# A change to a kernel

A Trainium2 kernel in raw Bass. Each change is traced through the code before it is run; then its result is given, and at the end why.

## The inputs

From the reference program:

~~~python
kernel_name = 'mk_decoder_preln_d1_seqx_r4_af1ab0'
~~~

The reference program's inputs, by name, type and shape:

~~~text
x: float32 [2, 512, 1024]
ctx_4096: float32 [2, 1024, 1024]
L0_attn_w_qkv: float32 [1536, 1024]
L0_attn_b_qkv: float32 [1536]
L0_attn_w_o: float32 [1024, 1024]
L0_attn_b_o: float32 [1024]
L0_xattn_x1_scale: float32 [1]
L0_xattn_x1_zp: float32 [1]
L0_xattn_x2_scale: float32 [1]
L0_xattn_x2_zp: float32 [1]
L0_ffn_W_org: float32 [1024, 1024]
L0_ffn_lora_down: float32 [8, 1024, 64]
L0_ffn_lora_up: float32 [8, 64, 1024]
L0_ffn_lora_keys: float32 [8, 128]
L0_ffn_Wq: float32 [128, 1024]
~~~

## The kernel

This version passes the check below. Parts that the changes do not touch are left out, as marked.

~~~python
from contextlib import ExitStack
from concourse import mybir
F32 = mybir.dt.float32
F32R = mybir.dt.float32r
BF16 = mybir.dt.bfloat16
I32 = mybir.dt.int32
ALU = mybir.AluOpType
ACT = mybir.ActivationFunctionType
AX_X = mybir.AxisListType.X
P = 128
B, S, D = 2, 512, 1024
HD = 32
NH, NKV = 32, 8
GROUP = NH // NKV
NT = S // P
KD = D // P
VW = NKV * HD
NW = 512
NN = D // NW
E, RANK = 8, 64
ER = E * RANK
KR = ER // P
KCTX = 1024 // P
EPS = 1e-5
SCALE = HD ** -0.5
ROUTE_SCALE = 128 ** -0.5
MASKED = -1e20
HIGHEST = 3e38
RSQRT_SEED = float(0x5F3759DF)
ROUND = 12582912.0
HALF_RANGE = 128.0
W_SLOTS = 8
TAIL_W_SLOTS = 3
STAGE_SLOTS = 4
TAIL_STAGE_SLOTS = 4
P_SLOTS = 4
ROPE_SLOTS = 4
LATE_ROPES = 4
PROBT_SLOTS = 6
MAX_SLOTS = 8
GROUPS = B * NKV
UNITS = GROUPS * NT * GROUP
ROPES = B * (NKV + 2)
ROUTE_OPS = 7
WEIGH_AT = 4
TERMS = 3
SPLIT_LAG = 4
SUM_AFTER = 1
class Gemm:
    def __init__(self, kind, b, nb, tiles, kts, width, per):
        self.kind, self.b, self.nb, self.tiles = kind, b, nb, tiles
        self.kts, self.width, self.per = kts, width, per
        self.first_piece = 0
    def piece(self, k):
        return self.first_piece + k // self.per
class Plan:
    STEP_US = {"q": 0.69, "k": 0.69, "v": 0.37, "cross": 0.23}
    UNIT_US = 0.62
    LEAD = 14
    TILES = list(range(NT))
    CROSS_ORDER = [(0, 0), (0, 1), (0, 2), (1, 0), (1, 1), (1, 2), (0, 3), (1, 3)]
    CORRECT_ORDER = CROSS_ORDER
    def __init__(self):
        self.gemms, self.pieces, self.steps, self.tiles = [], [], [], []
        self.last_step, self.tile_no = {}, {}
        v = self.add("v", 0, 0, self.TILES, KD, VW, 2)
        ks = [self.add("k", 0, c, self.TILES, KD, P, 4) for c in range(2)]
        for t in range(NT):
            for g in [v] + ks:
                self.add_tile(g, t)
        self.token_steps = len(self.steps) // NT
        for g in range(NKV):
            self.whole("q", 0, g, [0], KD, S, 4)
        self.whole("k", 1, 0, [0], KD, S, 4)
        self.whole("v", 1, 0, self.TILES, KD, VW, 2)
        self.whole("k", 1, 1, [0], KD, S, 4)
        for g in range(NKV):
            self.whole("q", 1, g, [0], KD, S, 4)
        self.out(0)
        self.cross(0)
        self.base(0)
        self.whole("down", 0, 0, self.TILES, KD, ER, 1)
        self.out(1)
        self.tail_piece = len(self.pieces)
        self.whole("up", 0, 0, self.TILES, KR, NW, 1)
        self.cross(1)
        self.whole("up", 0, 1, self.TILES, KR, NW, 1)
        self.base(1)
        self.whole("down", 1, 0, self.TILES, KD, ER, 1)
        for nb in range(NN):
            self.whole("up", 1, nb, self.TILES, KR, NW, 1)
        self.by = {(g.kind, g.b, g.nb): g for g in self.gemms}
        self.first_step = {}
        for s, (g, n, k) in enumerate(self.steps):
            self.first_step.setdefault((g.kind, g.b, g.nb), s)
            self.last_step[g.kind, g.b, g.nb, n] = s
            p = self.pieces[g.piece(k)]
            p["first"] = min(p["first"], s)
            p["last"] = s
        self.ropes = [("k", 0, 0), ("k", 0, 1)] + [("q", 0, g) for g in range(NKV)]
        self.ropes += [("k", 1, 0), ("k", 1, 1)] + [("q", 1, g) for g in range(NKV)]
        self.rope_no = {key: m for m, key in enumerate(self.ropes)}
        self.cut()
        self.place()
    def add(self, kind, b, nb, tiles, kts, width, per):
        g = Gemm(kind, b, nb, tiles, kts, width, per)
        g.first_piece = len(self.pieces)
        for k in range(0, kts, per):
            self.pieces.append({"kind": kind, "b": b, "nb": nb, "k": k // per, "first": 1 << 30, "last": 0})
        self.gemms.append(g)
        return g
    def add_tile(self, g, n):
        if not (g.kind == "k" and g.b == 0):
            self.tile_no[g.kind, g.b, g.nb, n] = len(self.tiles)
            self.tiles.append((g, n))
        for k in range(g.kts):
            self.steps.append((g, n, k))
    def whole(self, *what):
        g = self.add(*what)
        for n in g.tiles:
            self.add_tile(g, n)
    def out(self, b):
        for nb in range(NN):
            self.whole("out", b, nb, self.TILES, KD, NW, 1)
    def cross(self, b):
        halves = [self.add("cross", b, nb, self.TILES, KCTX, NW, 1) for nb in range(NN)]
        for nb, n in self.CROSS_ORDER:
            self.add_tile(halves[nb], n)
    def base(self, b):
        for nb in range(NN):
            self.whole("base", b, nb, self.TILES, KD, NW, 1)
    def us(self, s):
        return self.STEP_US.get(self.steps[s][0].kind, 0.69)
    FIRST_UNIT = ("q", 0, 4)
    STRETCHES = [(("out", 0, 0), 137), (("cross", 0, 0), 46), (None, 4), (("base", 0, 0), 20), (None, 4),
                 (("down", 0, 0), 45)]
    def cut(self):
        self.slots, self.at = [], []
        now = 14.0
        for t in range(NT):
            self.slots.append((self.token_steps * t, self.token_steps * (t + 1)))
            self.at.append(now)
            now += 7.0
        for s in range(self.token_steps * NT, self.first_step[self.FIRST_UNIT]):
            self.slots.append((s, s + 1))
            self.at.append(now)
            now += self.us(s)
        self.first_unit_slot = len(self.slots)
        s, u = self.first_step[self.FIRST_UNIT], 0
        for end, units in self.STRETCHES:
            stop = s if end is None else self.first_step[end]
            total = sum(self.us(x) for x in range(s, stop))
            done = 0.0
            for v in range(units):
                s0 = s
                while s < stop and done + self.us(s) / 2 < total * (v + 1) / units:
                    done += self.us(s)
                    s += 1
                self.slots.append((s0, s))
                self.at.append(now)
                now += self.UNIT_US + sum(self.us(x) for x in range(s0, s))
            assert s == stop
            u += units
        assert u == UNITS
        for s in range(s, len(self.steps)):
            self.slots.append((s, s + 1))
            self.at.append(now)
            now += self.us(s)
        self.slot_of = {}
        for j, (a, b) in enumerate(self.slots):
            for s in range(a, b):
                self.slot_of[s] = j
    def after(self, j, us):
        t = self.at[j] + us
        while j < len(self.slots) - 1 and self.at[j] < t:
            j += 1
        return j
    def place(self):
        self.w_slot, self.w_before, self.stage_slot, self.stage_before = [], [], [], []
        self.ready_slot, self.fetch_slot = [], []
        held, at, ring, last = {}, 0, W_SLOTS, 0
        raw_held = {}
        for p, piece in enumerate(self.pieces):
            if p == self.tail_piece:
                ring = W_SLOTS + TAIL_W_SLOTS
            if piece["kind"] == "cross" and piece["nb"] == 1:
                slot = self.w_slot[p - KCTX]
            else:
                slot, at = at % ring, at % ring + 1
            halves = ("hi", "lo") if piece["kind"] != "cross" else (("hi",) if piece["nb"] == 0 else ("lo",))
            before = sorted({held[slot, h] for h in halves if (slot, h) in held})
            for h in halves:
                held[slot, h] = p
            self.w_slot.append(slot)
            self.w_before.append(before)
            free = max([self.slot_of[self.pieces[q]["last"]] + 1 for q in before] + [0])
            if slot >= W_SLOTS:
                free = max(free, self.first_unit_slot + UNITS + 6)
            wanted = self.slot_of[max(0, piece["first"] - self.LEAD)]
            last = max(last, free, wanted)
            self.ready_slot.append(last)
            stages = STAGE_SLOTS if p < self.tail_piece else STAGE_SLOTS + TAIL_STAGE_SLOTS
            raw = p % stages if p < self.tail_piece else (p - self.tail_piece + STAGE_SLOTS) % stages
            q = raw_held.get(raw)
            raw_held[raw] = p
            self.stage_slot.append(raw)
            self.stage_before.append(q)
            self.fetch_slot.append(0 if q is None else self.ready_slot[q] + 1)
        self.norm_slot = {}
        for t in range(NT):
            self.norm_slot[1, 1, t] = NT // 2 + t // 2
            for b in range(B):
                self.norm_slot[2, b, t] = self.slot_of[self.last_step["out", b, 1, t]]
                self.norm_slot[3, b, t] = self.slot_of[self.last_step["cross", b, 1, max(t, SUM_AFTER)]]
def count(engines, upto, engine):
    return sum(e == engine for e in engines[:upto + 1])
class Once:
    def __init__(self, engine):
        self.engine, self.seen = engine, {}
    def wait_ge(self, semaphore, value):
        if self.seen.get(semaphore.name, 0) < value:
            self.seen[semaphore.name] = value
            self.engine.wait_ge(semaphore, value)
def decoder_layer(nc, x, ctx_kv, w_qk, w_v, b_qk, b_v, w_o, b_o, w_org, lora_down, lora_up, keys, w_q,
                  quant, rope, ident, ident_b, mask_b, out):
    plan = Plan()
    with ExitStack() as stack:
        def sb(name, shape, dt=F32):
            return stack.enter_context(nc.sbuf_tensor(name, shape, dt))
        def bank(name):
            return stack.enter_context(nc.psum_tensor(name, [P, 512], F32))
        def sem(name):
            return stack.enter_context(nc.semaphore(name))
        act_t = [sb(f"act_t{i}", [P, 2, KD, S], F32R) for i in range(3)]
        NORM_T, ATTN_T, FFN_T, LORA_T = (0, 2), (1, 0), (1, 0), (2, 1)
        def quantised_t(b, k):
            return act_t[1][:, 0, k, :] if b == 0 else act_t[2][:, k // 4, 4 + k % 4, :]
# ... lines 238 to 283 left out
        rope_dram = nc.dram_tensor("rope_dram", [ROPES, P * S], F32, kind="Internal").ap()
# ... lines 285 to 296 left out
        def slot_hi(p, a, b):
            low = plan.pieces[p]["kind"] == "cross" and plan.pieces[p]["nb"] == 1
            return w_spaces[plan.w_slot[p]][1 if low else 0][:, a:b]
        def slot_lo(p, a, b):
            return w_spaces[plan.w_slot[p]][1][:, a:b]
        def raw_of(p):
            return stage_spaces[plan.stage_slot[p]]
# ... lines 304 to 319 left out
        def rope_space(m):
            if m >= ROPES - LATE_ROPES:
                return {"raw": rope_tmp[:, ROPE_SLOTS + 2 + m % 2, :], "sin": xnorm[:, 1, 0:S], "swap": xnorm[:, 1, S:2 * S]}
            return {"raw": rope_tmp[:, m % ROPE_SLOTS, :], "sin": rope_tmp[:, ROPE_SLOTS + m % 2, :],
                    "swap": rope_tmp[:, ROPE_SLOTS + 2 + m % 2, :]}
# ... lines 325 to 387 left out
        g_xbias = sem("g_xbias")
        kinds = [p["kind"] for p in plan.pieces]
        piece_on = []
        early = [p for p, piece in enumerate(plan.pieces) if (piece["kind"], piece["b"]) == ("q", 0) and piece["nb"] < 4
                 or piece["kind"] == "out" and p % 2]
        for p, kind in enumerate(kinds):
            if kind == "cross":
                piece_on.append("scalar" if p % 2 else "vector")
            elif p < 8 and p % 2 or p in early:
                piece_on.append("vector")
            else:
                piece_on.append("gpsimd")
        probt_on = ["vector" if u % 2 else "scalar" for u in range(UNITS)]
        tile_on = ["scalar" if g.kind in ("q", "k") else "vector" for g, _ in plan.tiles]
        def piece_done(p):
            engine = piece_on[p]
            return {"scalar": a_piece, "vector": v_piece, "gpsimd": g_piece}[engine], count(piece_on, p, engine)
        def probt_done(u):
            engine = probt_on[u]
            return {"scalar": a_probt, "vector": v_probt}[engine], count(probt_on, u, engine)
        def tile_done(no):
            if tile_on[no] == "scalar":
                return a_evac, 2 + count(tile_on, no, "scalar")
            return v_evac, count(tile_on, no, "vector")
        def tile_whole(kind, b, nb, n):
            return t_step, plan.last_step[kind, b, nb, n] + 1
        def evacuated(kind, b, nb, n):
            return tile_done(plan.tile_no[kind, b, nb, n])
        def rounded(p):
            return kinds[:p + 1].count("cross")
        def norm_no(which, b, t):
            return {(1, 0): 0, (1, 1): 4, (2, 0): 8, (3, 0): 12, (2, 1): 16, (3, 1): 20}[which, b] + t
        def turned_no(which, b, t, half):
            return {(1, 0): 0, (1, 1): 8, (2, 0): 16, (3, 0): 24, (2, 1): 32, (3, 1): 40}[which, b] + 2 * t + half
        def low_no(which, b, t, half):
            return {(1, 0): 0, (1, 1): 8, (3, 0): 16, (3, 1): 24}[which, b] + 2 * t + half
        def sums_no(b, t, half):
            return 8 * b + 2 * t + half
        def corrected(b, nb, t):
            return v_corr, NT * NN * b + plan.CORRECT_ORDER.index((nb, t)) + 1
        def unit(u):
            return u // (NT * GROUP), u // GROUP % NT, u % GROUP
        def last_unit(gi):
            return NT * GROUP * (gi + 1) - 1
        def roped(m):
            return d_roped[m % ROPE_SLOTS], 16 * (m // ROPE_SLOTS + 1)
        def ends_at(u, lag):
            v = u - lag
            if 0 <= v < UNITS and v % (NT * GROUP) == NT * GROUP - 1:
                yield v // (NT * GROUP)
        first_unit = plan.first_unit_slot
        norm_at, chain_at, apply_at, xt_at, low_at, qs_at, q8_at = {}, {}, {}, {}, {}, {}, {}
        for (which, b, t), j in sorted(plan.norm_slot.items(), key=lambda item: item[1]):
            shared = first_unit <= j < first_unit + UNITS
            def later(at, us, slots):
                return at + slots if first_unit <= at < first_unit + UNITS else plan.after(at, us)
            j += 1 if which > 1 and shared else 0
            while j in norm_at and which > 1:
                j += 1
            norm_at.setdefault(j, []).append((which, b, t, 0))
            j += 1 if shared else 0
            norm_at.setdefault(j, []).append((which, b, t, 1))
            chain_at.setdefault(j, []).append((which, b, t))
            a = NT - 1 + t if which == 1 else later(j, 2.5, 2)
            while a in apply_at:
                a += 1
            apply_at[a] = (which, b, t)
            if which == 2:
                qs_at[later(a, 0.0, 1)] = (b, t)
                q8_at[later(a, 1.6, 2)] = (b, t)
                turn = later(a, 3.5, 4)
            else:
                turn = NT + 2 + 8 * t if which == 1 else later(a, 1.2, 2)
            turn = max([turn] + [at + 2 for at in xt_at])
            second = turn + 4 if which == 1 else later(turn, 2.0, 2)
            for half, at in enumerate((turn, second)):
                xt_at[at] = (which, b, t, half)
                low_at[at + (1 if first_unit <= at < first_unit + UNITS else 0)] = (which, b, t, half)
        turn_evac_at, rope_mult_at, rope_add_at, rope_out_at = {}, {}, {}, {}
        for m, (kind, b, nb) in enumerate(plan.ropes):
            g = plan.by[kind, b, nb]
            j = plan.slot_of[plan.last_step[kind, b, nb, g.tiles[-1]]] + 1
            turn_evac_at.setdefault(j, []).append(m)
            rope_mult_at.setdefault(plan.after(j, 0.5), []).append(m)
            rope_add_at.setdefault(plan.after(j, 5.5), []).append(m)
            rope_out_at.setdefault(plan.after(j, 7.0), []).append(m)
        x_again_at = {}
        for t in range(NT):
            last_job = ROPES - 1 if t == NT - 1 else ROPES - LATE_ROPES - 1
            x_again_at.setdefault(next(j for j, ms in rope_out_at.items() if last_job in ms) + 2, []).append(t)
        bias_at = {max(j for j, ts in x_again_at.items() if t in ts) + 4 + 2 * t: t for t in range(NT)}
        swap_at = {j + 1: ms for j, ms in rope_mult_at.items()}
        load_at = {}
        for gi in range(GROUPS):
            for i in range(NT):
                early = first_unit + NT * GROUP * (gi - 2) + GROUP * (i + 1) + 1 + SPLIT_LAG + 2
                load_at.setdefault(max(early, 0) if gi > 1 else 0, []).append((gi, i))
        split_at = {}
        for gi in range(1, GROUPS):
            for i in range(NT):
                split_at[first_unit + NT * GROUP * (gi - 1) + GROUP * (i + 1) + 1 + SPLIT_LAG] = (gi, i)
        def sync_program(engine):
            e = Once(engine)
            def load_x(b, t):
                engine.dma_start(residual[b][:, t, :], x[b, t * P:(t + 1) * P, :]).then_inc(d_x[t], 16)
            def load_second(t):
                engine.dma_start(x_second[:, t, :], x[1, t * P:(t + 1) * P, :]).then_inc(d_xb[t], 16)
            def fetch(p):
                q = plan.stage_before[p]
                if q is not None:
                    e.wait_ge(*piece_done(q))
                elif plan.stage_slot[p] >= STAGE_SLOTS:
                    e.wait_ge(t_pv, GROUPS * NT)
                engine.dma_start(raw_of(p), source_of(p)).then_inc(d_stage[plan.stage_slot[p]], 16)
            def load_output_bias(b):
                if b:
                    e.wait_ge(t_xt, turned_no(3, 0, NT - 1, 1) + 1)
                engine.dma_start(xnorm[:, 0, :], b_o.to_broadcast([P, D])).then_inc(d_bo, 16)
            def swap(m):
                r = rope_space(m)
                e.wait_ge(g_rope, 2 * m + 2)
                if m > ROPES - LATE_ROPES:
                    e.wait_ge(g_add, m)
                engine.dma_start(r["swap"][0:P // 2, :], r["sin"][P // 2:P, :]).then_inc(d_swap[m % 2], 16)
                engine.dma_start(r["swap"][P // 2:P, :], r["sin"][0:P // 2, :]).then_inc(d_swap[m % 2], 16)
            def put_roped(m):
                e.wait_ge(g_add, m + 1)
                raw = rope_space(m)["raw"]
                if plan.ropes[m][0] == "k":
                    dst, src = rope_dram[m].rearrange("(p c) -> p c", p=P), raw
                else:
                    dst, src = rope_dram[m].rearrange("(i p c) -> p i c", i=NT, p=P), raw.rearrange("p (i c) -> p i c", i=NT)
                engine.dma_start(dst, src).then_inc(d_roped[m % ROPE_SLOTS], 16)
            def load_keys(gi):
                b, g = divmod(gi, NKV)
                m = plan.rope_no["k", b, g // GROUP]
                if gi:
                    e.wait_ge(v_klo, gi)
                    e.wait_ge(a_khi, gi)
                e.wait_ge(*roped(m))
                rows = rope_dram[m].rearrange("(r h c) -> h r c", r=HD, h=GROUP)[g % GROUP]
                engine.dma_start(k_stage[:, :], rows.unsqueeze(0).to_broadcast([TERMS, HD, S])).then_inc(d_kstage, 16)
            def load_queries(gi, i):
                m = plan.rope_no["q", gi // NKV, gi % NKV]
                if gi:
                    e.wait_ge(v_qlo, NT * (gi - 1) + i + 1)
                    e.wait_ge(a_qhi, NT * (gi - 1) + i + 1)
                e.wait_ge(*roped(m))
                rows = rope_dram[m].rearrange("(i r w) -> i r w", i=NT, r=HD)[i]
                engine.dma_start(q_stage[:, i, :], rows.unsqueeze(0).to_broadcast([TERMS, HD, GROUP * P])).then_inc(d_qstage[i], 16)
# ... lines 538 to 562 left out
            for j, (first, end) in enumerate(plan.slots):
                while fetched < len(plan.pieces) and plan.fetch_slot[fetched] <= j:
                    fetch(fetched)
                    fetched += 1
# ... lines 567 to 597 left out
        def store(engine, e, b, t, nb):
            e.wait_ge(*evacuated("up", b, nb, t))
            engine.dma_start(out[b, t * P:(t + 1) * P, nb * NW:(nb + 1) * NW],
                             residual[b][:, t, nb * NW:(nb + 1) * NW]).then_inc(d_out[t][nb], 16)
        def own_banks(which, b):
            return (which, b) in ((1, 0), (1, 1), (2, 1), (3, 1))
        def tensor_program(engine):
            e = Once(engine)
            misc_free = []
            def take_misc():
                for semaphore, value in misc_free:
                    e.wait_ge(semaphore, value)
                misc_free.clear()
            def turn_tokens(which, b, t, half):
# ... lines 612 to 631 left out
                elif which == 2:
                    e.wait_ge(*probt_done(UNITS - 2 + half))
                src = xnorm[:, t % 2, :] if which > 1 else x_second[:, t, :] if b else xres[:, t, :]
                wide, unit_m = psum[:, :], ident_sb[:, :]
                if which == 2:
                    src, wide, unit_m = src.bitcast(BF16), psum[:, :].bitcast(BF16)[:, 0:4 * P], identb_sb[:, :]
                for c in range(4):
                    k = 4 * half + c
                    last = engine.transpose(wide[:, c * P:(c + 1) * P], src[:, k * P:(k + 1) * P], unit_m)
                last.then_inc(t_xt, 1)
                if not own:
                    misc_free.append((a_xt, turned_no(which, b, t, half) + 1) if which == 2 else
                                     (v_xt, low_no(which, b, t, half) + 1))
            def score(u):
                gi, i, h = unit(u)
                length = (i + 1) * P
                e.wait_ge(v_klo, gi + 1)
                e.wait_ge(v_qlo, NT * gi + i + 1)
                if u >= 2:
                    e.wait_ge(v_max, u - 1)
                else:
                    e.wait_ge(a_evac, u + 1)
                engine.matmul(score_bank[u % 2][:, 0:length], q_stack[0:TERMS * HD, i, h * P:(h + 1) * P],
                              k_stack[0:TERMS * HD, gi % 2, 0:length], start=True, stop=True).then_inc(t_score, 1)
            def turn_probabilities(u):
                i = unit(u)[1]
                dst = probt_bank[u % 2]
                e.wait_ge(a_exp, u + 1)
                if u >= 2:
                    e.wait_ge(*probt_done(u - 2))
                else:
                    e.wait_ge(v_xt, low_no(1, 1, NT - 1, u % 2) + 1)
                for c in range(i + 1):
                    last = engine.transpose(dst[:, c * P:(c + 1) * P], prob[:, u % P_SLOTS, c * P:(c + 1) * P],
                                            ident_sb[:, :])
                last.then_inc(t_turned, 1)
            def values(w):
                gi, i = divmod(w, NT)
# ... lines 670 to 676 left out
                for c in range(i + 1):
                    for h in range(GROUP):
                        last = engine.matmul(
                            pv_bank[h * HD:(h + 1) * HD, i * P:(i + 1) * P], values_sb[:, b, c, g * HD:(g + 1) * HD],
                            prob_t[:, (u + h) % PROBT_SLOTS, c * P:(c + 1) * P], start=(c == 0), stop=(c == i))
                last.then_inc(t_pv, 1)
            def turn_inverse(gi):
                e.wait_ge(a_wide, gi + 1)
                take_misc()
                for i in range(NT):
                    last = engine.transpose(misc_bank[:, i * P:(i + 1) * P],
                                            inv_wide[:, i, :, :].rearrange("p h d -> p (h d)"), ident_sb[:, :])
                last.then_inc(t_inv, 1)
                misc_free.append((a_inv, gi + 1))
            def multiply_keys():
                e.wait_ge(d_keys, 32)
                take_misc()
                for k in range(KD):
                    last = engine.matmul(misc_bank[:, k * E:(k + 1) * E], wq_raw[:, k * P:(k + 1) * P], keys_sb[:, :],
                                         start=True, stop=True)
                last.then_inc(t_keys, 1)
                misc_free.append((v_keys, 1))
            def weigh(b):
                e.wait_ge(v_route, ROUTE_OPS * b + 2)
                e.wait_ge(v_keys, 1)
                take_misc()
                for k in range(KD):
                    last = engine.matmul(misc_bank[:, 0:E], mean_t[:, k:k + 1].to_broadcast([P, P]), keys_d[:, k, :],
                                         start=(k == 0), stop=(k == KD - 1))
                last.then_inc(t_weigh, 1)
                misc_free.append((a_route, b + 1))
            def sum_context(b, nb):
                e.wait_ge(g_ctx, (KCTX - 1) * (NN * b + nb + 1))
                e.wait_ge(v_const, 1)
                take_misc()
                engine.matmul(misc_bank[:, :], ones_r[:, :].to_broadcast([P, P]), ctx_add[:, :],
                              start=True, stop=True).then_inc(t_ctx, 1)
                misc_free.append((v_ctx, NN * b + nb + 1))
# ... lines 715 to 744 left out
            def step(s):
# ... lines 746 to 757 left out
                for c, (lhs, rhs) in enumerate(pairs):
                    last = engine.matmul(dst, lhs, rhs, start=(k == 0 and c == 0),
                                         stop=(k == g.kts - 1 and c == len(pairs) - 1))
                last.then_inc(t_step, 1)
                if (g.kind, n, k) == ("cross", SUM_AFTER, KCTX - 1):
                    sum_context(g.b, g.nb)
# ... lines 764 to 784 left out
        def scalar_program(engine):
            e = Once(engine)
            def make_high(p):
                raw, slot = raw_of(p), plan.stage_slot[p]
                nth = sum(plan.stage_slot[q] == slot for q in range(p + 1))
                e.wait_ge(d_stage[slot], 16 * nth)
                if kinds[p] == "cross":
                    e.wait_ge(v_const, 3)
                    engine.activation(raw, raw, ACT.Relu, bias=quant_sb[:, 3:4],
                                      scale=inv_scale[:, 2:3]).then_inc(a_hi, 1)
                    return
                wait_w_slot(e, p)
                engine.activation(slot_hi(p, 0, NW), raw, ACT.Copy).then_inc(a_hi, 1)
            def centre(p):
                e.wait_ge(v_round, rounded(p))
                wait_w_slot(e, p)
                engine.activation(slot_hi(p, 0, NW), raw_of(p), ACT.Copy,
                                  bias=-(ROUND + HALF_RANGE)).then_inc(a_piece, 1)
# ... lines 803 to 836 left out
            def queries_high(gi, i):
                e.wait_ge(d_qstage[i], 16 * (gi + 1))
                if gi:
                    e.wait_ge(t_score, NT * GROUP * (gi - 1) + GROUP * (i + 1))
                engine.activation(q_stack[0:TERMS * HD, i, :], q_stage[:, i, :], ACT.Copy).then_inc(a_qhi, 1)
            def keys_high(gi):
                e.wait_ge(d_kstage, 16 * (gi + 1))
                if gi >= 2:
                    e.wait_ge(t_score, last_unit(gi - 2) + 1)
                engine.activation(k_stack[0:TERMS * HD, gi % 2, :], k_stage[:, :], ACT.Copy).then_inc(a_khi, 1)
            def exponentials(u):
                gi, i, h = unit(u)
                length, col, m = (i + 1) * P, i * GROUP + h, u % MAX_SLOTS
                e.wait_ge(v_max, u + 1)
                if gi >= 2:
                    e.wait_ge(v_inv, gi - 1)
                engine.activation(prob[:, u % P_SLOTS, 0:length], prob[:, u % P_SLOTS, 0:length], ACT.Exp,
                                  bias=neg_max[:, m:m + 1], scale=-1.0,
                                  accum_out=row_sum[:, gi % 2, col:col + 1]).then_inc(a_exp, 1)
            def take_out_turned(u):
                length = (unit(u)[1] + 1) * P
                e.wait_ge(t_turned, u + 1)
                if u >= PROBT_SLOTS:
                    e.wait_ge(t_pv, (u - PROBT_SLOTS) // GROUP + 1)
                engine.activation(prob_t[:, u % PROBT_SLOTS, 0:length], probt_bank[u % 2][:, 0:length],
                                  ACT.Copy).then_inc(a_probt, 1)
            def spread(gi):
                e.wait_ge(v_inv, gi + 1)
                if gi:
                    e.wait_ge(g_attn, gi)
                engine.activation(inv_wide[:, :, :, :].rearrange("p i h d -> p (i h) d"),
                                  inv_sum[:, :].unsqueeze(2).to_broadcast([P, NT * GROUP, HD]),
                                  ACT.Copy).then_inc(a_wide, 1)
            def take_out_inverse(gi):
                e.wait_ge(t_inv, gi + 1)
                engine.activation(attn, misc_bank[:, :], ACT.Copy).then_inc(a_inv, 1)
            def attn_high(gi):
                b, g = divmod(gi, NKV)
                e.wait_ge(v_attn, gi + 1)
                engine.activation(act_t[ATTN_T[b]][:, 0, g, :], attn, ACT.Copy).then_inc(a_attn, 1)
            def tokens_high(which, b, t, half):
                e.wait_ge(t_xt, turned_no(which, b, t, half) + 1)
                psum = probt_bank[half] if own_banks(which, b) else misc_bank
                src = psum[:, :] if which != 2 else psum[:, :].bitcast(BF16)[:, 0:4 * P]
                engine.activation(tokens_dst(which, b, t, half)[0], src.rearrange("p (k c) -> p k c", k=4),
                                  ACT.Copy).then_inc(a_xt, 1)
            def quantise_third(b, t):
                tile = xnorm[:, t % 2, :]
                e.wait_ge(v_qx, NT * b + t + 1)
                if b:
                    e.wait_ge(v_corr, NT * NN)
                engine.activation(tile.bitcast(BF16)[:, 0:D], tile, ACT.Copy, bias=-(ROUND + HALF_RANGE),
                                  accum_out=row_corr[:, t:t + 1]).then_inc(a_q8, 1)
            def down_high(b, m):
                no = plan.tile_no["down", b, 0, m]
                e.wait_ge(*tile_whole("down", b, 0, m))
                e.wait_ge(v_route, ROUTE_OPS * (b + 1))
                engine.activation(act_t[LORA_T[b]][:, 0, m, :], dense_bank[no % 2][:, :], ACT.Copy,
                                  scale=coef_rows[:, m:m + 1]).then_inc(a_down, 1)
            def route_exp(b):
                e.wait_ge(v_route, ROUTE_OPS * b + 4)
                e.wait_ge(t_weigh, b + 1)
                engine.activation(coef[:, 0, :], misc_bank[:, 0:E], ACT.Exp, bias=soft[:, 1:2], scale=ROUTE_SCALE,
                                  accum_out=soft[:, 2:3]).then_inc(a_route, 1)
            made = 0
            for made in range(4):
                make_high(made)
            normalise(1, 0, 0)
            for half in range(2):
                tokens_high(1, 0, 0, half)
            for made in range(4, 8):
                make_high(made)
            made = 8
            for j, (first, end) in enumerate(plan.slots):
                u = j - first_unit
                if j < NT - 1:
                    normalise(1, 0, j + 1)
                    for half in range(2):
                        tokens_high(1, 0, j + 1, half)
                for gi in ends_at(u, 5):
                    take_out_inverse(gi)
                for m in turn_evac_at.get(j, ()):
                    add_bias(m)
                if j == first_unit:
                    keys_high(0)
                    for i in range(NT):
                        queries_high(0, i)
                if 0 <= u - 3 < UNITS and probt_on[u - 3] == "scalar":
                    take_out_turned(u - 3)
                if 0 <= u < UNITS:
                    exponentials(u)
                if j in xt_at:
                    tokens_high(*xt_at[j])
                if j in apply_at:
                    normalise(*apply_at[j])
                if j in split_at:
                    gi, i = split_at[j]
                    if i == 0:
                        keys_high(gi)
                    queries_high(gi, i)
                while made < len(plan.pieces) and plan.ready_slot[made] <= j:
                    make_high(made)
                    if piece_on[made] == "scalar":
                        centre(made)
                    made += 1
                for gi in ends_at(u, 2):
                    spread(gi)
                for gi in ends_at(u, 7):
                    attn_high(gi)
                if j in q8_at:
                    quantise_third(*q8_at[j])
                for s in range(first, end):
                    g, n, k = plan.steps[s]
                    if (g.kind, n, k) == ("down", 0, WEIGH_AT):
                        route_exp(g.b)
                    if g.kind == "down" and k == g.kts - 1:
                        down_high(g.b, n)
        def wait_w_slot(e, p):
            for q in plan.w_before[p]:
                piece = plan.pieces[q]
                e.wait_ge(t_step, piece["last"] + 1)
                if piece["kind"] == "cross":
                    e.wait_ge(g_ctx, (KCTX - 1) * (NN * piece["b"] + piece["nb"] + 1))
            if plan.w_slot[p] >= W_SLOTS and not plan.w_before[p]:
                e.wait_ge(t_score, UNITS)
        def tokens_dst(which, b, t, half):
            region = act_t[NORM_T[b] if which == 1 else FFN_T[b]]
            cols = slice(t * P, (t + 1) * P)
            if which == 2 and b == 1:
                return act_t[2][:, half, 4:8, cols], None
            return region[:, 0, 4 * half:4 * half + 4, cols], region[:, 1, 4 * half:4 * half + 4, cols]
        def vector_program(engine):
            e = Once(engine)
            done = {"ln": 0, "route": 0}
            def low_piece(p):
                e.wait_ge(a_hi, p + 1)
                if kinds[p] != "cross":
                    engine.tensor_tensor(slot_lo(p, 0, NW), raw_of(p), slot_hi(p, 0, NW).bitcast(F32),
                                         ALU.subtract).then_inc(v_piece, 1)
                    return
                engine.tensor_scalar(raw_of(p), raw_of(p), 255.0, ROUND, ALU.min, ALU.add).then_inc(v_round, 1)
                if piece_on[p] == "vector":
                    e.wait_ge(v_round, rounded(p))
                    wait_w_slot(e, p)
                    engine.tensor_scalar(slot_hi(p, 0, NW), raw_of(p), -(ROUND + HALF_RANGE), None,
                                         ALU.add).then_inc(v_piece, 1)
            def queries_low(gi, i):
                rows = slice(2 * HD, 3 * HD)
                e.wait_ge(a_qhi, NT * gi + i + 1)
                engine.tensor_tensor(q_stack[rows, i, :], q_stage[rows, i, :], q_stack[rows, i, :].bitcast(F32),
                                     ALU.subtract).then_inc(v_qlo, 1)
            def keys_low(gi):
                rows = slice(HD, 2 * HD)
                e.wait_ge(a_khi, gi + 1)
                engine.tensor_tensor(k_stack[rows, gi % 2, :], k_stage[rows, :], k_stack[rows, gi % 2, :].bitcast(F32),
                                     ALU.subtract).then_inc(v_klo, 1)
            def maximum(u):
                gi, i, h = unit(u)
                length, m = (i + 1) * P, u % MAX_SLOTS
                e.wait_ge(t_score, u + 1)
                e.wait_ge(d_mask, 16)
                if u >= P_SLOTS:
                    e.wait_ge(t_turned, u - P_SLOTS + 1)
                engine.tensor_tensor_reduce(prob[:, u % P_SLOTS, 0:length], score_bank[u % 2][:, 0:length],
                                            mask_sb[:, S - length:S], -1.0, HIGHEST, ALU.add, ALU.min,
                                            neg_max[:, m:m + 1]).then_inc(v_max, 1)
            def take_out_turned(u):
                length = (unit(u)[1] + 1) * P
                e.wait_ge(t_turned, u + 1)
                if u >= PROBT_SLOTS:
                    e.wait_ge(t_pv, (u - PROBT_SLOTS) // GROUP + 1)
                engine.tensor_copy(prob_t[:, u % PROBT_SLOTS, 0:length],
                                   probt_bank[u % 2][:, 0:length]).then_inc(v_probt, 1)
            def invert(gi):
                e.wait_ge(a_exp, last_unit(gi) + 1)
                if gi:
                    e.wait_ge(a_wide, gi)
                engine.reciprocal(inv_sum[:, :], row_sum[:, gi % 2, :]).then_inc(v_inv, 1)
            def scale_values(gi):
                e.wait_ge(a_inv, gi + 1)
                e.wait_ge(t_pv, NT * gi + NT)
                engine.tensor_tensor(attn, pv_bank[:, :], attn, ALU.mult).then_inc(v_attn, 1)
            def ln(instruction):
                instruction.then_inc(v_ln, 1)
                done["ln"] += 1
            def wait_ln():
                e.wait_ge(v_ln, done["ln"])
# ... lines 1024 to 1041 left out
            def tokens_low(which, b, t, half):
                if which == 2:
                    return
                psum = probt_bank[half] if own_banks(which, b) else misc_bank
                src = psum[:, :].rearrange("p (k c) -> p k c", k=4)
                hi, lo = tokens_dst(which, b, t, half)
                e.wait_ge(a_xt, turned_no(which, b, t, half) + 1)
                if which == 3:
                    if b:
                        e.wait_ge(v_route, 2)
                    engine.tensor_reduce(tok_sum[:, t, 4 * half:4 * half + 4], src, AX_X, ALU.add).then_inc(v_sums, 1)
                engine.tensor_tensor(lo, src, hi.bitcast(F32), ALU.subtract).then_inc(v_xt, 1)
            def quantise_second(b, t):
                tile = xnorm[:, t % 2, :]
                e.wait_ge(a_qx, NT * b + t + 1)
                engine.tensor_scalar(tile, tile, 255.0, ROUND, ALU.min, ALU.add).then_inc(v_qx, 1)
            def row_correction(b, t):
                e.wait_ge(a_q8, NT * b + t + 1)
                engine.tensor_scalar(row_corr[:, t:t + 1], row_corr[:, t:t + 1], shift_sum[:, 0:1], scale12[:, 2:3],
                                     ALU.add, ALU.mult).then_inc(v_rowc, 1)
            def take_out_context(b, nb):
                e.wait_ge(t_ctx, NN * b + nb + 1)
                e.wait_ge(v_const, 7)
                if b:
                    e.wait_ge(v_corr, NT * NN)
                else:
                    e.wait_ge(g_rope, 2 * ROPES)
                engine.tensor_scalar(ctx_sum[nb], misc_bank[:, :], scale12[:, 1:2], None, ALU.mult).then_inc(v_ctx, 1)
            def correct(b, t, nb):
                dst = residual[b][:, t, nb * NW:(nb + 1) * NW]
                e.wait_ge(v_rowc, NT * b + t + 1)
                e.wait_ge(v_ctx, NN * b + nb + 1)
                e.wait_ge(*evacuated("cross", b, nb, t))
                engine.scalar_tensor_tensor(dst, ctx_sum[nb], row_corr[:, t:t + 1], dst, ALU.add,
                                            ALU.add).then_inc(v_corr, 1)
            def take_out_tile(s):
# ... lines 1078 to 1101 left out
                else:
                    dst = residual[g.b][:, n, cols]
                    if g.kind == "base":
                        e.wait_ge(*corrected(g.b, g.nb, n))
                    else:
                        e.wait_ge(*evacuated("base", g.b, g.nb, n))
                    engine.tensor_tensor(dst, src[:, :], dst, ALU.add).then_inc(v_evac, 1)
            def routed(instruction):
                instruction.then_inc(v_route, 1)
                done["route"] += 1
            def wait_routed():
                e.wait_ge(v_route, done["route"])
            def route_mean(b):
                e.wait_ge(v_sums, sums_no(b, NT - 1, 1) + 1)
                if b:
                    e.wait_ge(t_weigh, 1)
                routed(engine.tensor_reduce(mean_t[:, :], tok_sum[:, :, :].rearrange("p t k -> p k t"), AX_X, ALU.add))
                wait_routed()
                routed(engine.tensor_scalar(mean_t[:, :], mean_t[:, :], 1.0 / S, None, ALU.mult))
            def route_softmax(b):
                e.wait_ge(t_weigh, b + 1)
                routed(engine.tensor_reduce(soft[:, 0:1], misc_bank[:, 0:E], AX_X, ALU.max, negate=True))
                wait_routed()
                routed(engine.tensor_scalar(soft[:, 1:2], soft[:, 0:1], ROUTE_SCALE, None, ALU.mult))
            def route_coefficients(b):
                e.wait_ge(a_route, b + 1)
                routed(engine.reciprocal(soft[:, 3:4], soft[:, 2:3]))
                wait_routed()
                routed(engine.tensor_scalar(coef[:, 1, :], coef[:, 0, :], soft[:, 3:4], None, ALU.mult))
                wait_routed()
                if b:
                    e.wait_ge(*evacuated("down", 0, 0, KR - 1))
                pairs = coef[:, 1, :].rearrange("p (m two) -> p m two", two=2)
                engine.tensor_copy(coef_rows[0:RANK, :], pairs[0:RANK, :, 0])
                routed(engine.tensor_copy(coef_rows[RANK:P, :], pairs[RANK:P, :, 1]))
            def constants():
                e.wait_ge(d_quant, 16)
                engine.reciprocal(inv_scale[:, :], quant_sb[:, :]).then_inc(v_const, 1)
                engine.tensor_tensor(scale12[:, 0:1], quant_sb[:, 0:1], quant_sb[:, 2:3], ALU.mult).then_inc(v_const, 1)
                engine.tensor_scalar(shift[:, :], quant_sb[:, :], -1.0, HALF_RANGE, ALU.mult, ALU.add).then_inc(v_const, 1)
                e.wait_ge(v_const, 4)
                engine.tensor_scalar(scale12[:, 1:3], shift[:, 1:4:2], scale12[:, 0:1], None, ALU.mult).then_inc(v_const, 1)
                engine.tensor_scalar(shift_sum[:, :], shift[:, 1:2], float(KCTX * P), None, ALU.mult).then_inc(v_const, 2)
            engine.memset(ones_r[:, :].bitcast(F32), 1.0).then_inc(v_const, 1)
            for t in range(2):
# ... lines 1147 to 1155 left out
            for j in range(len(plan.slots)):
# ... lines 1157 to 1172 left out
                if j == first_unit:
                    keys_low(0)
                    for i in range(NT):
                        queries_low(0, i)
                if 0 <= u < UNITS:
                    maximum(u)
                if 0 <= u - 3 < UNITS and probt_on[u - 3] == "vector":
                    take_out_turned(u - 3)
                if j - 1 in split_at:
                    gi, i = split_at[j - 1]
                    if i == 0:
                        keys_low(gi)
                    queries_low(gi, i)
                for s in range(*plan.slots[j]):
                    g, n, k = plan.steps[s]
                    if (g.kind, n, k) == ("down", 0, WEIGH_AT):
                        route_softmax(g.b)
                        route_coefficients(g.b)
                    if (g.kind, n, k) == ("cross", SUM_AFTER, KCTX - 1):
                        take_out_context(g.b, g.nb)
                while made < len(plan.pieces) and plan.ready_slot[made] <= j:
                    if kinds[made] == "cross" or piece_on[made] == "vector":
                        low_piece(made)
                    made += 1
                lag = 1 if 0 <= u < UNITS else 0
                first_out, end_out = end_out, plan.slots[j - lag][1]
                for s in range(first_out, end_out):
                    g, n, k = plan.steps[s]
                    if k == g.kts - 1 and g.kind not in ("q", "k"):
                        take_out_tile(s)
                for gi in ends_at(u, 1):
                    invert(gi)
                for gi in ends_at(u, 6):
                    scale_values(gi)
                for part in norm_at.get(j, ()):
                    norm_stats(*part)
                if j in qs_at:
                    quantise_second(*qs_at[j])
                if j in q8_at:
                    row_correction(*q8_at[j])
        def gpsimd_program(engine):
            e = Once(engine)
            done = {"ln": 0}
            def rotate(m):
                r = rope_space(m)
                e.wait_ge(a_evac, m + 1)
                e.wait_ge(d_rope, 16)
                if m == ROPES - LATE_ROPES:
                    e.wait_ge(t_xt, turned_no(1, 1, NT - 1, 1) + 1)
                elif m > ROPES - LATE_ROPES:
                    e.wait_ge(d_swap[(m - 1) % 2], 32 * ((m - 1) // 2 + 1))
                engine.tensor_tensor(r["sin"], r["raw"], rope_sb[:, 1, :], ALU.mult).then_inc(g_rope, 1)
                engine.tensor_tensor(r["raw"], r["raw"], rope_sb[:, 0, :], ALU.mult).then_inc(g_rope, 1)
            def add_swapped(m):
                r = rope_space(m)
                e.wait_ge(d_swap[m % 2], 32 * (m // 2 + 1))
                e.wait_ge(g_rope, 2 * m + 2)
                engine.tensor_tensor(r["raw"], r["raw"], r["swap"], ALU.add).then_inc(g_add, 1)
            def ln(instruction):
                instruction.then_inc(g_ln, 1)
                done["ln"] += 1
            def wait_ln():
                e.wait_ge(g_ln, done["ln"])
            def norm_chain(which, b, t):
# ... lines 1237 to 1239 left out
                e.wait_ge(v_stats, norm_no(which, b, t) + 1)
                ln(engine.tensor_scalar(ve, var, EPS, None, ALU.add))
                ln(engine.tensor_scalar(vh, var, EPS, -0.5, ALU.add, ALU.mult))
                wait_ln()
# ... lines 1244 to 1261 left out
            def low_piece(p):
                e.wait_ge(a_hi, p + 1)
                engine.tensor_tensor(slot_lo(p, 0, NW), raw_of(p), slot_hi(p, 0, NW).bitcast(F32),
                                     ALU.subtract).then_inc(g_piece, 1)
            def add_context(p):
                b, nb, k = plan.pieces[p]["b"], plan.pieces[p]["nb"], plan.pieces[p]["k"]
                e.wait_ge(*piece_done(p))
                if k == 1:
                    e.wait_ge(*piece_done(p - 1))
                    if b or nb:
                        e.wait_ge(t_ctx, NN * b + nb)
                else:
                    e.wait_ge(g_ctx, (KCTX - 1) * (NN * b + nb) + k - 1)
                first = slot_hi(p - 1, 0, NW).bitcast(F32) if k == 1 else ctx_add[:, :].bitcast(F32)
                engine.tensor_tensor(ctx_add[:, :], first, slot_hi(p, 0, NW).bitcast(F32), ALU.add).then_inc(g_ctx, 1)
            def attn_low(gi):
                b, g = divmod(gi, NKV)
                dst = act_t[ATTN_T[b]]
                e.wait_ge(a_attn, gi + 1)
                engine.tensor_tensor(dst[:, 1, g, :], attn, dst[:, 0, g, :].bitcast(F32),
                                     ALU.subtract).then_inc(g_attn, 1)
            def add_output_bias(b, t):
                e.wait_ge(d_bo, 16 * (b + 1))
                e.wait_ge(d_x[t], 16 * (2 + b))
                engine.tensor_tensor(residual[b][:, t, :], residual[b][:, t, :], xnorm[:, 0, :],
                                     ALU.add).then_inc(g_xbias, 1)
# ... lines 1288 to 1294 left out
            made = 8
            for j in range(len(plan.slots)):
                u = j - first_unit
                if j < NT - 2:
# ... lines 1299 to 1325 left out
def kernel(x, ctx_4096, L0_attn_w_qkv, L0_attn_b_qkv, L0_attn_w_o, L0_attn_b_o, L0_xattn_x1_scale,
# ... lines 1327 to 1362 left out
    for name, a in arrays.items():
        feeds[f"in_{name}"] = np.ascontiguousarray(a)
        args.append(nc.dram_tensor(f"in_{name}", a.shape, mybir.dt.from_np(a.dtype), kind="ExternalInput").ap())
    args.append(nc.dram_tensor("out_y", (B, S, D), F32, kind="ExternalOutput").ap())
# ... lines 1367 to 1370 left out
~~~

## The check

Each version is built for the chip and then run in the instruction-level simulator with its race detector on. The run must end, and the outputs must be finite and agree with the reference within bounds. A version can fail by a data race, a semaphore race, a deadlock, NaN or inf, wrong values, a read of memory that it has not written, or a refusal by the build. The simulator fills memory that was never written with NaN and refuses most reads of bytes that still belong to an earlier tile.

## Change 1, to the kernel above

~~~diff
--- before.py
+++ after.py
@@ -46,6 +46,7 @@
 TERMS = 3
 SPLIT_LAG = 4
 SUM_AFTER = 1
+CENTRE_LAG = 2
 class Gemm:
     def __init__(self, kind, b, nb, tiles, kts, width, per):
         self.kind, self.b, self.nb, self.tiles = kind, b, nb, tiles
@@ -455,11 +456,11 @@
             if which == 2:
                 qs_at[later(a, 0.0, 1)] = (b, t)
                 q8_at[later(a, 1.6, 2)] = (b, t)
-                turn = later(a, 3.5, 4)
+                turn = later(a, 3.5, 5)
             else:
-                turn = NT + 2 + 8 * t if which == 1 else later(a, 1.2, 2)
+                turn = NT + 2 + 8 * t if which == 1 else later(a, 1.2, 3)
             turn = max([turn] + [at + 2 for at in xt_at])
-            second = turn + 4 if which == 1 else later(turn, 2.0, 2)
+            second = turn + 4 if which == 1 else later(turn, 2.0, 3)
             for half, at in enumerate((turn, second)):
                 xt_at[at] = (which, b, t, half)
                 low_at[at + (1 if first_unit <= at < first_unit + UNITS else 0)] = (which, b, t, half)
@@ -906,7 +907,7 @@
                 tokens_high(1, 0, 0, half)
             for made in range(4, 8):
                 make_high(made)
-            made = 8
+            made, centred = 8, 8
             for j, (first, end) in enumerate(plan.slots):
                 u = j - first_unit
                 if j < NT - 1:
@@ -936,9 +937,11 @@
                     queries_high(gi, i)
                 while made < len(plan.pieces) and plan.ready_slot[made] <= j:
                     make_high(made)
-                    if piece_on[made] == "scalar":
-                        centre(made)
                     made += 1
+                while centred < made and plan.ready_slot[centred] + CENTRE_LAG <= j:
+                    if piece_on[centred] == "scalar":
+                        centre(centred)
+                    centred += 1
                 for gi in ends_at(u, 2):
                     spread(gi)
                 for gi in ends_at(u, 7):
@@ -1190,7 +1193,7 @@
                         route_coefficients(g.b)
                     if (g.kind, n, k) == ("cross", SUM_AFTER, KCTX - 1):
                         take_out_context(g.b, g.nb)
-                while made < len(plan.pieces) and plan.ready_slot[made] <= j:
+                while made < len(plan.pieces) and plan.ready_slot[made] + (1 if 0 <= u < UNITS else 0) <= j:
                     if kinds[made] == "cross" or piece_on[made] == "vector":
                         low_piece(made)
                     made += 1
~~~

### Trace

1. Hunks in order.
 - `CENTRE_LAG = 2`: a new constant, read only in `scalar_program`.
 - Turn schedule: `later(a, 3.5, 5)`, `later(a, 1.2, 3)`, `later(turn, 2.0, 3)`. These move `xt_at` and `low_at` by a slot or more inside the unit stretch. They touch `misc_bank`, `xnorm`, `t_xt`, `a_xt`, `v_xt`.
 - `made, centred = 8, 8` and the split of `make_high` from `centre`. These touch the raw stages, `w_spaces`, `a_hi`, `a_piece`, `v_round`, `d_stage`.
 - Vector `low_piece` delayed by one slot within the units. It touches `v_round`, `v_piece` and the same stages.

2. Names. `CENTRE_LAG` is a module global, and `centred` is set before the loop. Pieces 0 to 7 are q/k/v kinds, with none on "scalar", so starting `centred` at 8 skips no centre. `a_piece` is still raised in ascending p, which is what `count(piece_on, p, engine)` assumes. No new operand appears. At the end of the slot list, a centre with lag 2 needs `ready_slot + 2 <= last j`. Cross pieces are far from the end (base, down and up follow), so none is dropped.

3. Turn schedule in the unit stretch. The units are cut 137, 46, 4, 20, 4, 45. `out(0)` has 64 steps over units 137 to 182, and `cross(0)` has 64 steps over units 187 to 206. Its first norm (2,0,0) is due near unit 165: stats 166 and 167, `apply` 169, turn 174 (formerly 173), second 177 (formerly 175). Tile 2 reuses the `xnorm` half of tile 0, with apply about 181, after 177. Tile 3 has apply about 186, after tile 1's second half at about 183. The turns of tile 3 fall about 191 and 194, and the cross tiles that use n=3 begin at about unit 202.

4. Does `sum_context(0, 0)`, which also takes `misc_bank`, now cross with the turn of tile 3 near unit 191? Cross step 15, the last of (0,1), lies in unit 191. `take_misc` waits on whatever user was last: `a_xt` for a which=2 turn, `v_ctx` for the sum. The scalar's `tokens_high` and the vector's `take_out_context` sit in that same slot, and neither needs the other's later work as far as the printed lines show. The order inside the tensor slot is left out, but either order has its wait. No fault is shown here.

5. Stages and pieces. Before `tail_piece` the stage is `p % 4`. Piece numbers: v 4, k 4, q 16, giving 24; then k 2, v 4, k 2, q 16, giving 48; `out(0)` 16, giving 64. So `cross(0)` is pieces 64 to 79, nb=1 being 72 to 79. `piece_on` puts odd cross pieces on scalar. `tail_piece` comes after `out(1)`, so all of these use four stages.

6. Who frees a stage? `fetch(p)` does `q = plan.stage_before[p]` and `e.wait_ge(*piece_done(q))`. For an odd cross q that is `a_piece`, and only `centre` raises it (`.then_inc(a_piece, 1)`). Then `make_high(p)` waits `d_stage[slot]` at `16 * nth`, raised only by that fetch. So the scalar must issue `centre(q)` before `make_high(q + 4)`. The old loop centred each piece right after its `make_high`. The new one runs every due `make_high` first, then centres two slots later. The question is whether `ready_slot[q+4] <= ready_slot[q] + 2` ever holds for an odd cross q.

7. First half, nb=0. Piece 64+k takes the weight slot of out piece 56+k, whose last step is step 56+k of the out stretch. Step i lies in unit 137 + floor((i+0.5)·46/64), and ready is one slot later. Piece 65: i=57 gives 41, ready unit 179. Piece 69: i=61 gives 44, ready 182. Piece 67: i=59 gives 42, ready 180. Piece 71: i=63 gives 45, ready 183. The gaps are 3, so `centre(65)` at 181 precedes `make_high(69)` at 182, and `centre(67)` at 182 precedes `make_high(71)` at 183. These pass narrowly.

8. Second half, nb=1. `CROSS_ORDER` has three nb=0 tiles first, so piece 72+k is first used at cross step 24+k, and `wanted = slot_of[24+k-14]`, that is cross step 10+k. The "lo" half was last held by out piece 56+k, freed by unit 183, so `free` does not bind. `last` is 183 and does not bind either. Cross steps all cost 0.23, so step i falls in the smallest v with i+0.5 < 3.2(v+1). Unit 190 (v=3, bound 12.8) holds steps 10 to 12; unit 191 (bound 16) holds 13 to 15; unit 192 (bound 19.2) holds 16 to 18. Hence ready units are: 72, 73, 74 at 190; 75, 76, 77 at 191; 78, 79 at 192.

9. Pair (73, 77): both in stage 1, both on scalar, ready at 190 and 191. Scalar trips:
 - Unit 190: `make_high` of 72, 73, 74. `centred` stops at 72, because 190+2 > 190.
 - Unit 191: `make_high` of 75, 76, 77. For 77 the wait is `d_stage[1] >= 16*20 = 320` (pieces 1, 5, ..., 77 are twenty).
 - Unit 192: only here would `centre(73)` run, after the `made` loop.
 Sync: `fetch_slot[77]` is ready[73]+1, and `fetch(77)` waits `a_piece >= 5` (65, 67, 69, 71, 73). The fifth increment is `centre(73)`.

10. Can anything break this ring? `fetch(77)` is the twentieth DMA on stage 1, since the printed `then_inc(d_stage[...])` occurs once per piece, so 320 is unreachable without it. `a_piece` has no other printed increment, and no other piece's centre can supply the fifth, because 75 and later come after 73. The scalar runs its own program in order; the Trainium skill describes the ScalarE queue as strict FIFO, so `centre(73)` cannot overtake the blocked `make_high(77)`. The scalar waits for sync and sync waits for the scalar. The ring does not depend on timing.

11. Vector delay. `low_piece(73)` runs at unit 191 instead of 190, and it feeds `centre(73)` through `v_round`. It waits only on `a_hi >= 74`, already raised, and adds no second ring before the one above. Data order is kept: `low_piece` waits `a_hi`, `centre` waits `v_round`, `add_context` waits `piece_done`, and refetch waits `piece_done`. No race opens up.

12. Weighing. The turn delays show no fault, and the half at pieces 65 to 71 passes with one slot to spare. The pair 73/77 is a cycle certain on every schedule: `make_high(77)` needs `fetch(77)`, which needs `centre(73)`, issued later on the same engine. The forecast is a deadlock near unit 191, before any output can be compared.

Verdict before the run: it deadlocks (chance of passing: 3 in 100).

### Result

The version deadlocked.

~~~text
DeadlockException: Deadlock detected!
simulate(): machine quiescent with 19 timeline(s) still parked — deadlock:
  Core 0: ACT waits for SP, SP waits for ACT.
  Core 0: ACT is stuck at I-2003 (Activation, kernel.py:794): d_stage1 (Sem109) is 304 
~~~

## Trying a fix

Step 9 found it: 304 on `d_stage1` is 16·19; `make_high(77)` needs 320, while `fetch(77)` awaits the later `centre(73)`. The patch centres `stage_before` first. Separately, turns now reach units 209 and 214, after applies 207 and 210 that likely await them; those applies are moved too.

~~~diff
--- before.py
+++ after.py
@@ -450,5 +450,6 @@
             norm_at.setdefault(j, []).append((which, b, t, 1))
             chain_at.setdefault(j, []).append((which, b, t))
-            a = NT - 1 + t if which == 1 else later(j, 2.5, 2)
+            a = NT - 1 + t if which == 1 else max([later(j, 2.5, 2)] + [
+                at for at, key in xt_at.items() if at < first_unit + UNITS and key == (which, b, t - 2, 1)])
             while a in apply_at:
                 a += 1
@@ -937,4 +938,8 @@
                     queries_high(gi, i)
                 while made < len(plan.pieces) and plan.ready_slot[made] <= j:
+                    while centred <= (plan.stage_before[made] or 0):
+                        if piece_on[centred] == "scalar":
+                            centre(centred)
+                        centred += 1
                     make_high(made)
                     made += 1
~~~

`centre(73)` now precedes `make_high(77)`, and `centre(75)` precedes `make_high(79)`; each needs only a low piece from the vector's same slot. Applies of third-norm tiles 2 and 3 move to units 209 and 214, the slots of the turns that free `xnorm`, and no turn moves. The left-out tensor order, `normalise` and `norm_chain` carry the remaining risk, so a pass is likely but not sure. Chance of passing: 77 in 100.

The patched version passed the check.

The run confirms that both hunks together pass in the simulator, not on a chip. The patch cures the ring, but the centres of 73 and 75 lag one slot, not two; the applies move two and four slots later. Against "each needs only a low piece", `centre` also calls `wait_w_slot(e, p)`. The apply hunk guesses at left-out `normalise`; no run tested it alone, and its filter `at < first_unit + UNITS` leaves later applies as before.

## Why change 1 failed

The rule comes from the code: a wait may not precede, on one engine, the instruction that leads to its increment. In the first passing kernel `centre(made)` stood directly after `make_high(made)`, so a stage's owner was always centred before the next owner's wait. A chip would hang too; the Trainium skill's page on debugging hangs lists unsatisfiable semaphore waits as a cause.

The trace in hindsight. The forecast was right, and by the real cause: steps 6, 8, 9 and 10 hold.

Step 12, "The turn delays show no fault", is false. Step 3 followed only the `out(0)` norms. For (3,0,0) the turns are at units 206 and 209, while (3,0,2), on the same `xnorm` half, applies at 207. More plainly, (3,0,3) applies at 210, before both turns of (3,0,1), at 211 and 214; in the first passing kernel the same apply came before only the second of them, then at 211. That is a likely second deadlock, or an overwrite if `normalise` (left out) has no wait. No run showed it: the first fault stopped the failing version earlier, and the patched version moves those applies to 209 and 214.

Step 3's "apply about 181" is 180. The failing run settles steps 8 to 10. It does not settle step 4, which rested on left-out lines.

To carry over. When an operation that frees a staging slot is delayed on the engine that also waits for that slot's refill, compare the ready slots of successive owners, and check that each release is issued before the next owner's wait. When turns are delayed, check every norm kind against the next apply on the same buffer half.
